# A change to a kernel

A Trainium2 kernel in Tile. Each change is traced through the code before it is run; then its result is given, and at the end why.

## The kernel

This version passes the check below.

~~~python
from contextlib import ExitStack
import concourse.bass as bass
import concourse.tile as tile
from concourse import mybir
from concourse.masks import make_identity
from concourse._compat import with_exitstack
F32 = mybir.dt.float32
F32R = mybir.dt.float32r
BF16 = mybir.dt.bfloat16
I32 = mybir.dt.int32
U16 = mybir.dt.uint16
AF = mybir.ActivationFunctionType
ALU = mybir.AluOpType
AX = mybir.AxisListType
P = 128
HEADS = 8
HD = 32
GROUP = 4
N_KINDS = 4
EPS = 1e-5
SLOPE = 0.2
NEG_INF = -9000000000000000.0
MASKED = -1e30
BY_BLOCKS = (0, 1, 4, 5)
def place_of(h):
    return (h // 2 % 2) * P + (h // 4) * 2 * HD + (h % 2) * HD
FLOOR = 1e28
def by_chunk(place):
    return place.rearrange("p (c n) -> p c n", n=P)
@with_exitstack
def gnn_kernel(
    ctx: ExitStack,
    tc: tile.TileContext,
    x: bass.AP,
    adj: bass.AP,
    wq: bass.AP,
    bq: bass.AP,
    wk: bass.AP,
    bk: bass.AP,
    wv: bass.AP,
    bv: bass.AP,
    wo: bass.AP,
    bo: bass.AP,
    a_0: bass.AP,
    a_1: bass.AP,
    a_2: bass.AP,
    a_3: bass.AP,
    out: bass.AP,
):
    nc = tc.nc
    B, N, D = x.shape
    NT = N // P
    NC = D // P
    SCALE = HD ** (-0.5)
    HALF = 512
    NB = P // HD
    LAG = NT + 1
    LEAD = NT + 1
    KEY_STEPS = (6, 9, 10, 13, 16, 20, 22, 24)
    KEPT = LAG + 1
    const = ctx.enter_context(tc.tile_pool(name="const", bufs=1))
    graph = ctx.enter_context(tc.tile_pool(name="graph", bufs=2))
    keys = ctx.enter_context(tc.tile_pool(name="keys", bufs=1))
    work = ctx.enter_context(tc.tile_pool(name="work", bufs=2))
    ptp = ctx.enter_context(tc.tile_pool(name="ptp", bufs=7))
    dram = ctx.enter_context(tc.tile_pool(name="dram", bufs=2, space=bass.MemoryType.DRAM))
    small = ctx.enter_context(tc.tile_pool(name="small", bufs=4))
    ps_s = ctx.enter_context(tc.tile_pool(name="ps_s", bufs=1, space=bass.MemoryType.PSUM))
    ps_tr = ctx.enter_context(tc.tile_pool(name="ps_tr", bufs=2, space=bass.MemoryType.PSUM))
    ps_acc = ctx.enter_context(tc.tile_pool(name="ps_acc", bufs=2, space=bass.MemoryType.PSUM))
    banks = [ps_acc.tile([P, 2, D], F32, tag=f"acc{i}", name=f"acc{i}", bufs=1) for i in range(2)]
    sums_place, brief, early, late = (banks[i // 2][:, i % 2, :] for i in range(4))
    sides = [ps_s.tile([P, N], F32, tag=f"s{i}", name=f"s{i}") for i in range(2)]
    ident = const.tile([P, P], F32, name="ident")
    make_identity(nc, ident)
    less_half = const.tile([P, 1], F32, name="less_half")
    nc.vector.memset(less_half, -0.5)
    bq_t = const.tile([P, NC], F32, name="bq_t")
    bk_t = const.tile([P, NC], F32, name="bk_t")
    a_t = const.tile([P, NC, N_KINDS], F32, name="a_t")
    bv_t = const.tile([P, D], F32, name="bv_t")
    bo_t = const.tile([P, D], F32, name="bo_t")
    def load_biases():
        with nc.allow_non_contiguous_dma(reason="a few hundred elements, once"):
            nc.sync.dma_start(out=bq_t, in_=bq.rearrange("(c p) -> p c", p=P))
            nc.sync.dma_start(out=bk_t, in_=bk.rearrange("(c p) -> p c", p=P))
            for k, a in enumerate((a_0, a_1, a_2, a_3)):
                nc.sync.dma_start(out=a_t[:, :, k], in_=a.rearrange("(c p) o -> p (c o)", p=P))
        for i in range(2):
            nc.sync.dma_start(
                out=bv_t[:, i * P : (i + 1) * P].rearrange("p (r d) -> p r d", r=2),
                in_=bv.rearrange("(r i d) -> i r d", i=2, r=2)[i].partition_broadcast(P),
            )
        nc.sync.dma_start(out=bo_t, in_=bo.partition_broadcast(P))
    weight_rows = {}
    def load_weights():
        for w, name in ((wk, "wkT"), (wq, "wqT"), (wv, "wvT"), (wo, "woT")):
            weight_rows[name] = work.tile([P, NC, D], F32, tag="p", name=f"{name}_rows", bufs=4)
            nc.sync.dma_start(out=weight_rows[name], in_=w.rearrange("(c p) f -> p c f", p=P))
    def transposed_weight(name):
        rows = weight_rows[name]
        wt = const.tile([P, NC, D], F32, name=name)
        tr = ps_tr.tile([P, 4, P], F32, tag="tr", name=f"{name}_tr")
        for fc in range(NC):
            for oc in range(NC):
                nc.tensor.transpose(tr[:, fc * NC + oc, :], rows[:, oc, fc * P : (fc + 1) * P], ident)
        if name == "wvT":
            for fc in range(NC):
                nc.vector.tensor_copy(
                    wt[:, fc].rearrange("p (i r d) -> p r i d", i=2, r=2),
                    tr[:, fc * NC : (fc + 1) * NC].rearrange("p r (i d) -> p r i d", i=2),
                )
        else:
            nc.vector.tensor_copy(wt.rearrange("p c f -> p (c f)"), tr.rearrange("p c f -> p (c f)"))
        return wt
    def norm_of(mv):
        g = nc.gpsimd
        n = mv.shape[1]
        def place(name, dtype=F32):
            if n <= 4:
                return small.tile([P, 4], dtype, tag=name, name=name)[:, :n]
            places.append(name)
            return many[:, len(places) * n - n : len(places) * n].bitcast(dtype)
        places = []
        if n > 4:
            many = work.tile([P, D], F32, tag="ot", name="many", bufs=1)
        ve = place("ve")
        g.tensor_scalar(ve, mv[:, :, 1], EPS, None, ALU.add)
        half = place("half")
        g.tensor_scalar(half, ve, -0.5, None, ALU.mult)
        first = place("first", I32)
        g.tensor_scalar(first, ve.bitcast(I32), -0.5, float(0x5F3759DF), ALU.mult, ALU.add)
        r = place("r")
        g.tensor_copy(r, first.bitcast(F32))
        for _ in range(3):
            sq = place("sq")
            g.tensor_tensor(sq, r, r, ALU.mult)
            g.tensor_tensor(sq, sq, half, ALU.mult)
            g.tensor_scalar(sq, sq, 1.5, None, ALU.add)
            g.tensor_tensor(r, r, sq, ALU.mult)
        shift = place("shift")
        g.tensor_tensor(shift, mv[:, :, 0], r, ALU.mult)
        g.tensor_scalar(shift, shift, -1.0, None, ALU.mult)
        return r, shift
    def stats_place(n):
        if n > 4:
            return work.tile([P, n, nc.vector.BN_AGGR_DIM], F32, tag="oT", name="mv", bufs=1)
        return small.tile([P, 4, nc.vector.BN_AGGR_DIM], F32, tag="mv", name="mv")[:, :n, :]
    def stats_of(xt, mv):
        st = small.tile([P, nc.vector.BN_STATS_DIM], F32, tag="bnst")
        nc.vector.bn_stats(out=st, in_=xt)
        nc.vector.bn_aggr(out=mv, in_=st)
    qds, kds, vs, keysets, weights = {}, {}, {}, {}, {}
    class Piece:
        def __init__(self, b, first, n=1):
            self.b, self.first, self.n = b, first, n
            self.cols = slice(first * P, (first + n) * P)
            self.projected, self.halved, self.again, self.queries = [], [], [], []
            self.tags = ("xin", "h0", "hT", "halves", "hTm") if n == 1 else ("pT", "pT", "qt", "p", "blocks")
        def buffer(self, i, shape, dtype=F32):
            tag = self.tags[i]
            if tag == "pT":
                return ptp.tile(shape, dtype, tag=tag, name=tag)
            bufs = {"p": 4, "blocks": 3, "halves": 4, "qt": 2, "xin": 2}.get(tag, 1)
            return work.tile(shape, dtype, tag=tag, name=tag, bufs=bufs)
        def load(self, queue=nc.gpsimd):
            self.x = self.buffer(0, [P, self.n, D])
            queue.dma_start(
                out=self.x, in_=x[self.b, self.cols, :].rearrange("(t p) d -> p t d", p=P)
            )
        def stats(self):
            mv = stats_place(self.n)
            for t in range(self.n):
                stats_of(self.x[:, t, :], mv[:, t, :])
            self.norm = norm_of(mv)
        def normed(self):
            r, shift = self.norm
            self.h = self.buffer(1, [P, self.n, D])
            for t in range(self.n):
                nc.scalar.activation(
                    self.h[:, t, :], self.x[:, t, :], AF.Relu,
                    bias=shift[:, t : t + 1], scale=r[:, t : t + 1],
                )
        def turn(self):
            self.hT = self.buffer(2, [P, NC, self.n * P])
            self.hTm = self.buffer(4, [P, NC, self.n * P])
            for c in range(NC):
                if self.n > 1:
                    tr = ps_tr.tile([P, self.n, P], F32, tag="tr", name="trn0")
                elif c == 0:
                    tr = by_chunk(late)
                for t in range(self.n):
                    nc.tensor.transpose(
                        tr[:, c if self.n == 1 else t, :], self.h[:, t, c * P : (c + 1) * P], ident
                    )
                if self.n > 1:
                    nc.scalar.copy(self.hT[:, c, :], tr.rearrange("p t n -> p (t n)"))
                    nc.vector.tensor_copy(
                        self.hTm[:, c, :].rearrange("p (t k b) -> p t k b", t=self.n, b=NB),
                        tr.rearrange("p t (b k) -> p t k b", b=NB),
                    )
            self.h_ps = tr
        def turned(self):
            nc.scalar.copy(self.hT, self.h_ps)
            nc.scalar.copy(
                self.hTm.rearrange("p c (k b) -> p c k b", b=NB),
                self.h_ps.rearrange("p c (b k) -> p c k b", b=NB),
            )
        def project(self, which, oc):
            wT, bias = ((weights["wkT"], bk_t), (weights["wqT"], bq_t))[which]
            b, w = self.b, self.n * P
            if b not in kds:
                kds[b] = dram.tile([NC, P, 2, 2, N], F32, tag="kd", name=f"kd_{b}")
            if b not in qds and which == 1:
                qds[b] = dram.tile([NT, NC, P, 2, 2, P], F32, tag="qd", name=f"qd_{b}")
            if self.n > 1:
                ps = ps_tr.tile([P, w], F32, tag="tr", name="proj")
            else:
                ps = (late, early)[which][:, oc * P : (oc + 1) * P]
            for fc in range(NC):
                nc.tensor.matmul(
                    ps,
                    lhsT=wT[:, fc, oc * P : (oc + 1) * P],
                    rhs=(self.hT, self.hTm)[which][:, fc, :],
                    start=(fc == 0),
                    stop=(fc == NC - 1),
                )
            self.projected.append((which, oc, ps, bias))
        def high(self):
            which, oc, ps, bias = self.projected.pop(0)
            halves = self.buffer(3, [P, 2 * self.n * P], F32R)
            order = "p (w t n) -> p w t n" if which == 0 else "p (t w n) -> p w t n"
            parts = halves.rearrange(order, w=2, n=P)
            ps = ps.rearrange("p (t n) -> p t n", n=P)
            nc.scalar.activation(parts[:, 0], ps, AF.Identity, bias=bias[:, oc : oc + 1])
            self.halved.append((which, oc, ps, bias, halves, parts))
        def split(self):
            which, oc, ps, bias, halves, parts = self.halved.pop(0)
            nc.vector.scalar_tensor_tensor(
                parts[:, 1], ps, bias[:, oc : oc + 1], parts[:, 0].bitcast(F32), ALU.add, ALU.subtract
            )
            halves = halves.bitcast(F32)
            if which == 0:
                self.write_keys(oc, halves, nc.sync, 0)
                if self.n > 1:
                    self.write_keys(oc, halves, nc.scalar, 1)
                self.again.append((oc, halves))
            elif self.n > 1:
                to = qds[self.b][self.first : self.first + self.n, oc]
                for twice in range(2):
                    (nc.sync, nc.scalar)[twice].dma_start(
                        out=to[:, :, twice].rearrange("t p w n -> p t (w n)"),
                        in_=halves.rearrange("p (t x) -> p t x", t=self.n),
                    )
            else:
                self.queries.append((oc, halves))
        def write_queries(self):
            for oc, halves in self.queries:
                nc.sync.dma_start(
                    out=qds[self.b][self.first, oc].rearrange("p u w n -> p u (w n)"),
                    in_=halves.unsqueeze(1).to_broadcast([P, 2, 2 * P]),
                )
        def write_keys(self, oc, halves, queue, twice):
            queue.dma_start(
                out=kds[self.b][oc, :, :, twice, self.cols],
                in_=halves.rearrange("p (w n) -> p w n", w=2),
            )
        def write_again(self):
            while self.again:
                oc, halves = self.again.pop(0)
                self.write_keys(oc, halves, nc.gpsimd, 1)
        def values(self):
            b = self.b
            if b not in vs:
                vs[b] = graph.tile([P, NT, D], F32, tag="v", name=f"v_{b}")
            for t in range(self.n):
                ps = late if self.n == 1 else ps_tr.tile([P, D], F32, tag="tr", name="vproj")
                self.vproj = ps
                for i, hT in enumerate((self.hTm, self.hT)):
                    for fc in range(NC):
                        nc.tensor.matmul(
                            ps[:, i * P : (i + 1) * P],
                            lhsT=hT[:, fc, t * P : (t + 1) * P],
                            rhs=weights["wvT"][:, fc, i * P : (i + 1) * P],
                            start=(fc == 0),
                            stop=(fc == NC - 1),
                        )
                if self.n > 1:
                    self.biased(t)
        def biased(self, t=0):
            nc.vector.tensor_tensor(vs[self.b][:, self.first + t, :], self.vproj, bv_t, ALU.add)
    def load_key(b, h):
        kt = keys.tile([P, N], F32R, tag=f"k{h}", name=f"k{h}_{b}")
        c, r = divmod(h, GROUP)
        (nc.sync, nc.gpsimd)[b > 0].dma_start(
            out=kt.bitcast(F32),
            in_=kds[b][c, r * HD : (r + 1) * HD].rearrange("d w u n -> (d w u) n"),
        )
        keysets.setdefault(b, {})[h] = kt
    def mixed(rows):
        return rows.rearrange("(b k) n -> k b n", b=NB)
    def in_order(rows):
        return rows.rearrange("(k b) n -> b k n", b=NB)
    def blocks_of(p):
        blocks = work.tile([P, NB, NT, HD], F32, tag="blocks", bufs=3)
        nc.vector.transpose(blocks.rearrange("p b j q -> p j b q"), p)
        return blocks.rearrange("p b j q -> p b (j q)")
    def placed(blocks, pT):
        for a in range(NB):
            nc.sync.dma_start(
                out=pT[:, a * NT * HD : (a + 1) * NT * HD], in_=blocks[a * HD : (a + 1) * HD]
            )
        return pT.rearrange("p (a j q) -> p j a q", a=NB, j=NT)
    h1s, x1ds, masks = {}, {}, {}
    h1T = const.tile([P, NC, N], F32, name="h1T")
    mirror = const.tile([P, NT // 2, NT // 2, P], F32, name="mirror")
    def mirrored(t, first, end):
        half = NT // 2
        if t >= half:
            return [mirror[:, first - t - 1 : end - t - 1, t - half, :]]
        places = []
        for j in range(first, min(end, half)):
            row, at = (half - 1, t) if j == half - 1 else (half - 2, t + j - 1)
            places.append(mirror[:, row, at : at + 1, :])
        if end > half:
            places.append(mirror[:, t, max(first, half) - half : end - half, :])
        return places
    def mirrored_block(t, j):
        return mirrored(t, j, j + 1)[0][:, 0, :]
    kinds_seen = const.tile([P, B * NT], F32, name="kinds_seen")
    class Attend:
        def __init__(self, b, t):
            self.b, self.t = b, t
            self.rows = slice(t * P, (t + 1) * P)
            self.probs, self.turned = {}, {}
        def load_queries(self):
            self.qt = work.tile([P, HEADS, P], F32R, tag="qt")
            q = qds[self.b][self.t].rearrange("c (r d) u w n -> (d u w) (c r) n", d=HD)
            nc.sync.dma_start(out=self.qt.bitcast(F32), in_=q)
        def load(self):
            self.adj = work.tile([P, N], I32, tag="adj", bufs=1)
            (nc.gpsimd if self.b + self.t else nc.sync).dma_start(
                out=self.adj, in_=mixed(adj[self.b, self.rows, :])
            )
        def load_nodes(self):
            self.xb = work.tile([P, D], F32, tag="xb", bufs=1)
            nc.gpsimd.dma_start(out=self.xb, in_=mixed(x[self.b, self.rows, :]))
        def mask(self):
            nc.gpsimd.tensor_scalar(self.neg, self.adj, 0.0, MASKED, ALU.is_equal, ALU.mult)
            self.sums = small.tile([P, HEADS], F32, tag="sums")
        def add_bias(self):
            nc.gpsimd.tensor_tensor(self.xb, self.xb, bo_t, ALU.add)
        def flag(self):
            i = self.b * NT + self.t
            self.neg = work.tile([P, N], BF16, tag="neg", bufs=KEPT)
            masks[self.b, self.t] = self.neg
            nc.scalar.activation(
                self.neg, self.adj, AF.Square, bias=less_half, accum_out=kinds_seen[:, i : i + 1]
            )
        def scores(self, h):
            self.ps = sides[h in (3, 5, 7)]
            for nh in range(N // HALF):
                cols = slice(nh * HALF, (nh + 1) * HALF)
                nc.tensor.matmul(
                    self.ps[:, cols],
                    lhsT=self.qt[:, h, :],
                    rhs=keysets[self.b][h][:, cols],
                    start=True,
                    stop=True,
                )
        def softmax_max(self, h):
            p = work.tile([P, N], F32, tag="p", bufs=4)
            nmx = small.tile([P, 1], F32, tag="nmx")
            nc.vector.tensor_tensor_reduce(
                out=p, in0=sides[h in (3, 5, 7)], in1=self.neg, scale=-SCALE, scalar=FLOOR,
                op0=ALU.add, op1=ALU.min, accum_out=nmx,
            )
            self.probs[h] = (p, nmx)
        def softmax_exp(self, h):
            p, nmx = self.probs[h]
            nc.scalar.activation(p, p, AF.Exp, bias=nmx, scale=-1.0, accum_out=self.sums[:, h : h + 1])
        def turn(self, h, half):
            if half == 0:
                self.turned[h] = ptp.tile([P, NT, P], F32, tag="pT", name="pT")
            turn_half(self.probs[h][0], self.turned[h], half)
        def turn_blocks(self, h):
            self.blocks = blocks_of(self.probs[h][0])
        def place_blocks(self, h):
            self.turned[h] = placed(self.blocks, ptp.tile([P, N], F32, tag="pT", name="pT"))
        def reciprocals(self):
            rec = small.tile([P, HEADS], F32, tag="rec")
            nc.vector.tensor_scalar(rec, self.sums, 1e-30, None, ALU.max)
            nc.vector.reciprocal(rec, rec)
            self.wide = work.tile([P, HEADS, HD], F32, tag="wide", bufs=1)
            nc.gpsimd.tensor_copy(self.wide, rec.unsqueeze(2).to_broadcast([P, HEADS, HD]))
        def turn_reciprocals(self):
            self.rec_ps = by_chunk(brief)
            for g in range(NC):
                heads = self.wide[:, g * GROUP : (g + 1) * GROUP, :]
                nc.tensor.transpose(self.rec_ps[:, g, :], heads.rearrange("p g d -> p (g d)"), ident)
        def turned_reciprocals(self):
            self.recT = work.tile([P, NC, P], F32, tag="recT", bufs=1)
            nc.scalar.copy(self.recT, self.rec_ps)
        def combine(self, g):
            for j in range(NT):
                for r in range(GROUP):
                    h = g * GROUP + r
                    nc.tensor.matmul(
                        sums_place[r * HD : (r + 1) * HD, g * P : (g + 1) * P],
                        lhsT=vs[self.b][:, j, place_of(h) : place_of(h) + HD],
                        rhs=self.turned[h][:, j],
                        start=(j == 0),
                        stop=(j == NT - 1),
                    )
        def combined(self):
            self.oT = work.tile([P, NC, P], F32, tag="oT", bufs=1)
            nc.vector.tensor_tensor(self.oT, by_chunk(sums_place), self.recT, ALU.mult)
        def output(self):
            self.y = late
            for g in range(NC):
                nc.tensor.matmul(
                    self.y, lhsT=self.oT[:, g, :], rhs=weights["woT"][:, g, :], start=(g == 0), stop=(g == NC - 1)
                )
        def residual(self):
            self.x1 = work.tile([P, D], F32, tag="x1", bufs=1)
            nc.vector.tensor_tensor(self.x1, self.y, self.xb, ALU.add)
        def keep(self):
            if self.t == 0:
                x1ds[self.b] = dram.tile([N, D], F32, tag=f"x1d{self.b}", name=f"x1d_{self.b}", bufs=1)
            nc.sync.dma_start(out=x1ds[self.b][self.rows, :], in_=self.x1)
        def normed(self):
            if self.t == 0:
                h1s[self.b] = graph.tile([P, NT, D], F32, tag="h1", name=f"h1_{self.b}")
            r, shift = self.norm
            nc.scalar.activation(
                h1s[self.b][:, self.t, :], self.x1, AF.Relu, bias=shift[:, 0:1], scale=r[:, 0:1]
            )
        def turn_normed(self):
            tr = by_chunk(early)
            for c in range(NC):
                nc.tensor.transpose(tr[:, c, :], h1s[self.b][:, self.t, c * P : (c + 1) * P], ident)
            self.h1_ps = tr
        def turned_normed(self):
            nc.scalar.copy(
                h1T[:, :, self.rows].rearrange("p c (b k) -> p c b k", b=NB),
                self.h1_ps.rearrange("p c (k b) -> p c b k", b=NB),
            )
    def norms(tile_0, piece):
        both = [(a, x) for a, x in ((tile_0, tile_0 and tile_0.x1), (piece, piece and piece.x[:, 0, :])) if a]
        if both:
            mv = stats_place(len(both))
            for i, (_, xt) in enumerate(both):
                stats_of(xt, mv[:, i, :])
            r, shift = norm_of(mv)
            for i, (a, _) in enumerate(both):
                a.norm = r[:, i : i + 1], shift[:, i : i + 1]
    def turn_half(p, pT, half, copy=nc.scalar.copy):
        tr = ps_tr.tile([P, 4, P], F32, tag="tr", name="trp")
        for j in range(4):
            jj = half * 4 + j
            nc.tensor.transpose(tr[:, j, :], p[:, jj * P : (jj + 1) * P], ident)
        copy(pT[:, half * 4 : half * 4 + 4, :], tr)
    class Edges:
        def __init__(self, b, t, last=False):
            self.b, self.t, self.last = b, t, last
            self.rows = slice(t * P, (t + 1) * P)
            self.side = sides[t % 2 if last else 1]
            self.tags = {"sel": ("p", 4), "pT1": ("pT", 7)} if last else {}
            if last and t % 2:
                self.tags |= {"ha": ("hT", 1), "x1b": ("x1", 1)}
        def buffer(self, tag, shape):
            tag, bufs = self.tags.get(tag, (tag, 1))
            return (ptp if tag in ("pT", "pT1") else work).tile(shape, F32, tag=tag, name=tag, bufs=bufs)
        def prepare(self):
            self.ha = self.buffer("ha", [P, NC, P])
            for c in range(NC):
                nc.gpsimd.tensor_scalar(
                    self.ha[:, c].rearrange("p (k b) -> p k b", b=NB),
                    h1T[:, c, self.rows].rearrange("p (b k) -> p k b", b=NB),
                    a_t[:, c, 0:1], 0.0, ALU.mult, ALU.add,
                )
        def score(self, nh):
            first, end = nh * NT // 2, (nh + 1) * NT // 2
            for j in range(first, min(end, self.t)):
                block = self.side[:, j * P : (j + 1) * P]
                nc.tensor.transpose(
                    block.rearrange("p (b k) -> p k b", b=NB), mirrored_block(j, self.t), ident
                )
            cols = slice(max(first, self.t) * P, end * P)
            if self.t < end:
                for c in range(NC):
                    nc.tensor.matmul(
                        self.side[:, cols],
                        lhsT=self.ha[:, c, :],
                        rhs=h1T[:, c, cols],
                        start=(c == 0),
                        stop=(c == NC - 1),
                    )
        def keep(self, nh):
            first, end = max(nh * NT // 2, self.t + 1), (nh + 1) * NT // 2
            for place in mirrored(self.t, first, end) if first < end else ():
                width = place.shape[1]
                blocks = self.side[:, first * P : (first + width) * P]
                nc.scalar.copy(
                    place.rearrange("p j (k b) -> p j k b", b=NB),
                    blocks.rearrange("p (j b k) -> p j k b", b=NB, k=HD),
                )
                first += width
        def softmax_max(self):
            self.sel = self.buffer("sel", [P, N])
            self.top = small.tile([P, 1], F32, tag="top")
            nc.vector.tensor_tensor_reduce(
                out=self.sel, in0=self.side, in1=masks[self.b, self.t], scale=-SLOPE, scalar=3e38,
                op0=ALU.add, op1=ALU.min, accum_out=self.top,
            )
        def leak(self):
            if self.last:
                self.nmx = small.tile([P, 1], F32, tag="nmx1")
                for to, y in ((self.nmx, self.top), (self.sel, self.sel)):
                    nc.vector.scalar_tensor_tensor(to, y, 1 / SLOPE, y, ALU.mult, ALU.min)
                return
            g = nc.gpsimd
            less = small.tile([P, 1], F32, tag="less1")
            g.tensor_scalar(less, self.top, 0.0, 1 / SLOPE - 1, ALU.min, ALU.mult)
            self.nmx = small.tile([P, 1], F32, tag="nmx1")
            g.tensor_tensor(self.nmx, self.top, less, ALU.add)
            part = N // 4
            for i in range(4):
                sel = self.sel[:, i * part : (i + 1) * part]
                less = work.tile([P, part], F32, tag="less", bufs=1)
                g.tensor_scalar(less, sel, 0.0, 1 / SLOPE - 1, ALU.min, ALU.mult)
                g.tensor_tensor(sel, sel, less, ALU.add)
        def softmax_exp(self):
            self.total = small.tile([P, 1], F32, tag="total")
            nc.scalar.activation(
                self.sel, self.sel, AF.Exp, bias=self.nmx, scale=-1.0, accum_out=self.total
            )
        def load_nodes(self):
            self.x1 = self.buffer("x1b", [P, D])
            nc.gpsimd.dma_start(out=self.x1, in_=x1ds[self.b][self.rows, :])
        def turn_blocks(self):
            self.blocks = blocks_of(self.sel)
        def place_blocks(self):
            self.pT = placed(self.blocks, self.buffer("pT1", [P, N]))
        def gather(self, half):
            for j in range(half * NT // 2, (half + 1) * NT // 2):
                for a in range(NB):
                    nc.tensor.matmul(
                        sums_place[a * HD : (a + 1) * HD, :], lhsT=self.pT[:, j, a], rhs=h1s[self.b][:, j, :],
                        start=(j == 0), stop=(j == NT - 1),
                    )
        def store(self):
            rec = small.tile([P, 1], F32, tag="rec1")
            nc.vector.reciprocal(rec, self.total)
            ot = work.tile([P, D], F32, tag="ot", bufs=1)
            nc.vector.scalar_tensor_tensor(ot, sums_place, rec, self.x1, ALU.mult, ALU.add)
            nc.sync.dma_start(out=mixed(out[self.b, self.rows, :]), in_=ot)
    def layer_1_of_kinds(b):
        h1 = graph.tile([P, NT, D], F32, tag="h1", name=f"h1g_{b}")
        for t in range(NT):
            rows = slice(t * P, (t + 1) * P)
            xt = work.tile([P, D], F32, tag="x1", bufs=1)
            nc.sync.dma_start(out=xt, in_=in_order(x1ds[b][rows, :]))
            mv = stats_place(1)
            stats_of(xt, mv[:, 0, :])
            r, shift = norm_of(mv)
            nc.scalar.activation(h1[:, t, :], xt, AF.Relu, bias=shift[:, 0:1], scale=r[:, 0:1])
            tr = by_chunk((early, brief)[t % 2])
            for c in range(NC):
                nc.tensor.transpose(tr[:, c, :], h1[:, t, c * P : (c + 1) * P], ident)
            nc.scalar.copy(h1T[:, :, rows], tr)
        for t in range(NT):
            rows = slice(t * P, (t + 1) * P)
            at = work.tile([P, N], I32, tag="adj", bufs=1)
            nc.sync.dma_start(out=at, in_=adj[b, rows, :])
            xt = work.tile([P, D], F32, tag="x1b", bufs=1)
            nc.sync.dma_start(out=xt, in_=in_order(x1ds[b][rows, :]))
            code = work.tile([P, N], BF16, tag="neg", bufs=KEPT)
            nc.gpsimd.tensor_scalar(code, at, 5.0, 0.0, ALU.min, ALU.max)
            sel = work.tile([P, N], F32, tag="sel", bufs=1)
            nc.vector.memset(sel, NEG_INF)
            for k in range(N_KINDS):
                ha = work.tile([P, NC, P], F32, tag="ha", bufs=1)
                for c in range(NC):
                    nc.gpsimd.tensor_scalar(
                        ha[:, c], h1T[:, c, rows], a_t[:, c, k : k + 1], 0.0, ALU.mult, ALU.add
                    )
                is_k = work.tile([P, N], U16, tag="neg", bufs=KEPT)
                nc.vector.tensor_scalar(is_k, code, float(k + 1), None, ALU.is_equal)
                e = sides[k % 2]
                for nh in range(N // HALF):
                    cols = slice(nh * HALF, (nh + 1) * HALF)
                    for c in range(NC):
                        nc.tensor.matmul(
                            e[:, cols], lhsT=ha[:, c, :], rhs=h1T[:, c, cols],
                            start=(c == 0), stop=(c == NC - 1),
                        )
                nc.vector.copy_predicated(sel, is_k, e)
            nc.vector.scalar_tensor_tensor(sel, sel, SLOPE, sel, ALU.mult, ALU.max)
            nmx = small.tile([P, 1], F32, tag="nmx1")
            nc.vector.tensor_reduce(nmx, sel, AX.X, ALU.max, negate=True)
            total = small.tile([P, 1], F32, tag="total")
            nc.scalar.activation(sel, sel, AF.Exp, bias=nmx, scale=1.0, accum_out=total)
            pT = ptp.tile([P, NT, P], F32, tag="pT1", name="pT1g", bufs=1)
            for half in range(2):
                turn_half(sel, pT, half)
            o = late
            for j in range(NT):
                nc.tensor.matmul(o, lhsT=pT[:, j, :], rhs=h1[:, j, :], start=(j == 0), stop=(j == NT - 1))
            rec = small.tile([P, 1], F32, tag="rec1")
            nc.vector.reciprocal(rec, total)
            ot = work.tile([P, D], F32, tag="ot", bufs=1)
            nc.vector.scalar_tensor_tensor(ot, o, rec, xt, ALU.mult, ALU.add)
            nc.sync.dma_start(out=out[b, rows, :], in_=ot)
    def attend_of(s):
        return Attend(*divmod(s, NT)) if 0 <= s < B * NT else None
    def edges_of(s):
        s -= LAG
        return Edges(*divmod(s, NT), s >= (B - 1) * NT) if 0 <= s < B * NT else None
    def piece_of(s):
        s += LEAD
        return Piece(*divmod(s, NT)) if s < B * NT else None
    with tc.manual_schedule():
        first = [Piece(0, 0, 4), Piece(0, 4, 4)]
        piece_was, piece_next = Piece(1, 0), piece_of(0)
        now, nxt = attend_of(0), attend_of(1)
        for piece in first:
            piece.load(nc.sync)
        load_weights()
        piece_was.load(nc.sync)
        now.load()
        load_biases()
        piece_next.load(nc.sync)
        mv = stats_place(NT)
        for piece in first:
            for t in range(piece.n):
                stats_of(piece.x[:, t, :], mv[:, piece.first + t, :])
        r, shift = norm_of(mv)
        for piece in first:
            piece.norm = tuple(a[:, piece.first : piece.first + piece.n] for a in (r, shift))
            piece.normed()
        for name in ("wkT", "wqT", "wvT", "woT"):
            weights[name] = transposed_weight(name)
        piece_was.stats()
        for piece in first:
            piece.turn()
        for which in range(2):
            for piece in first:
                for oc in range(NC):
                    piece.project(which, oc)
                    piece.high()
                    piece.split()
            if which == 0:
                for h in range(HEADS):
                    load_key(0, h)
        now.load_queries()
        piece_was.normed()
        now.flag()
        now.mask()
        nxt.load()
        for piece in first:
            piece.values()
        piece, edge, edge_was = piece_next, None, None
        piece.stats()
        piece_was.turn()
        piece_was.turned()
        for oc in range(NC):
            piece_was.project(0, oc)
            piece_was.high()
        gone = was = None
        for s in range(B * NT + 1):
            b, t = divmod(s, NT)
            def load_keys(h, end):
                if t == NT - 1 and b + 1 < B and 2 * h + end in KEY_STEPS:
                    load_key(b + 1, KEY_STEPS.index(2 * h + end))
                if t == 0 and 0 < b < B and 2 * (HEADS + h) + end in KEY_STEPS:
                    load_key(b, KEY_STEPS.index(2 * (HEADS + h) + end))
            nxt2, edge_nxt, piece_nxt = attend_of(s + 2), edges_of(s + 1), piece_of(s + 1)
            for h in range(HEADS):
                ending, eh = (now, h - 1) if h >= 1 else (was, HEADS - 1)
                turning, th = (now, h - 2) if h >= 2 else (was, HEADS + h - 2)
                load_keys(h, 0)
                if now:
                    now.scores(h)
                if h == 0 and piece_was:
                    piece_was.split()
                if h == 1 and piece_was:
                    piece_was.split()
                if h == 2 and edge:
                    edge.softmax_max()
                if h == 5:
                    if was:
                        was.residual()
                    norms(was, piece_nxt)
                if h == 6 and edge_was:
                    edge_was.gather(1)
                if h == 6 and piece_was:
                    piece_was.split()
                    piece_was.split()
                    piece_was.write_queries()
                if now:
                    now.softmax_max(h)
                if h == 6 and edge_was:
                    edge_was.store()
                if ending:
                    ending.softmax_exp(eh)
                if h == 1 and gone:
                    gone.turned_normed()
                if h in (1, 2) and edge:
                    edge.keep(h - 1)
                if h == 3:
                    if piece_was:
                        piece_was.project(1, 0)
                        piece_was.project(1, 1)
                    if was:
                        was.combine(1)
                    if piece_was:
                        piece_was.biased()
                    if was:
                        was.combined()
                if turning and th in BY_BLOCKS:
                    turning.turn_blocks(th)
                    turning.place_blocks(th)
                elif turning:
                    turning.turn(th, 0)
                    turning.turn(th, 1)
                if h == 0:
                    if piece_was:
                        piece_was.write_again()
                    if edge:
                        edge.score(0)
                    if gone:
                        gone.turn_normed()
                    if edge_was:
                        edge_was.turn_blocks()
                        edge_was.place_blocks()
                if h == 1:
                    if edge:
                        edge.score(1)
                    if was:
                        was.reciprocals()
                    if piece_nxt:
                        piece_nxt.load()
                    if piece_was:
                        piece_was.write_again()
                if h == 2:
                    if nxt:
                        nxt.flag()
                        nxt.mask()
                    if piece_was:
                        piece_was.values()
                    if was:
                        was.turn_reciprocals()
                        was.turned_reciprocals()
                        was.add_bias()
                    if edge_was:
                        edge_was.load_nodes()
                if h == 3:
                    if nxt:
                        nxt.load_queries()
                    if edge:
                        edge.leak()
                if h == 4:
                    if was:
                        was.output()
                    if piece:
                        piece.normed()
                    if edge_nxt:
                        edge_nxt.prepare()
                    if nxt2:
                        nxt2.load()
                if h == 5:
                    if edge_was:
                        edge_was.gather(0)
                    if piece:
                        piece.turn()
                    if piece_was:
                        piece_was.high()
                        piece_was.high()
                    if piece:
                        piece.turned()
                if h == 6:
                    if edge:
                        edge.softmax_exp()
                    if was:
                        was.keep()
                    if now:
                        now.load_nodes()
                    if piece:
                        piece.project(0, 0)
                        piece.project(0, 1)
                if h == 7:
                    if now:
                        now.combine(0)
                    if piece:
                        piece.high()
                        piece.high()
                    if was:
                        was.normed()
                load_keys(h, 1)
            gone, was, now, nxt = was, now, nxt, nxt2
            edge_was, edge = edge, edge_nxt
            piece_was, piece = piece, piece_nxt
        gone.turn_normed()
        gone.turned_normed()
        tiles = [edge_was, edge] + [edges_of(B * NT + LAG - NT + t) for t in range(1, NT)]
        for i in range(1, len(tiles) + 2):
            edge = tiles[i] if i < len(tiles) else None
            if edge:
                edge.score(0)
                edge.score(1)
            if i <= len(tiles):
                tiles[i - 1].turn_blocks()
                tiles[i - 1].place_blocks()
            if i >= 3:
                tiles[i - 3].store()
            if i >= 2:
                tiles[i - 2].load_nodes()
            if edge:
                edge.keep(0)
                edge.keep(1)
                edge.softmax_max()
                edge.leak()
                edge.softmax_exp()
            if i + 1 < len(tiles):
                tiles[i + 1].prepare()
            if i >= 2:
                tiles[i - 2].gather(0)
                tiles[i - 2].gather(1)
        tiles[-1].store()
        seen = small.tile([P, B], F32, tag="seen", bufs=1)
        nc.vector.tensor_reduce(seen, kinds_seen.rearrange("p (b t) -> p b t", t=NT), AX.X, ALU.max)
        turned = ps_tr.tile([B, P], F32, tag="tr", name="seenT")
        nc.tensor.transpose(turned, seen, ident)
        most = small.tile([B, 1], F32, tag="most", bufs=1)
        nc.vector.tensor_reduce(most, turned, AX.X, ALU.max)
        row = ps_tr.tile([1, B], F32, tag="tr", name="row")
        nc.tensor.transpose(row, most, ident[:B, :B])
        top = small.tile([1, B + 1], F32, tag="tops", bufs=1)
        nc.vector.tensor_copy(top[:, :B], row)
        nc.vector.tensor_reduce(top[:, B : B + 1], top[:, :B], AX.X, ALU.max)
        other = small.tile([1, B + 1], I32, tag="other", bufs=1)
        nc.vector.tensor_scalar(other, top, N / 4 + 1.0, None, ALU.is_gt)
    def found(i):
        return nc.values_load(
            other[0:1, i : i + 1], min_val=0, max_val=1,
            skip_runtime_bounds_check_because="the result of a comparison is 0 or 1",
        )
    with tc.If(found(B) > 0):
        for b in range(B):
            with tc.If(found(b) > 0):
                layer_1_of_kinds(b)
_INS = [
    "x", "adj",
    "L0_gnn_Wq", "L0_gnn_bq", "L0_gnn_Wk", "L0_gnn_bk", "L0_gnn_Wv", "L0_gnn_bv", "L0_gnn_Wo", "L0_gnn_bo",
    "L1_gnn_a_0", "L1_gnn_a_1", "L1_gnn_a_2", "L1_gnn_a_3",
]
def kernel(**inputs):
    import numpy as np
    import concourse.bacc as bacc
    from concourse.bass_utils import run_bass_kernel_spmd
    nc = bacc.Bacc("TRN2", target_bir_lowering=False, num_devices=1)
    arrays, args = {}, []
    for name in _INS:
        a = np.ascontiguousarray(inputs[name])
        arrays[f"in_{name}"] = a
        args.append(nc.dram_tensor(f"in_{name}", a.shape, mybir.dt.from_np(a.dtype), kind="ExternalInput").ap())
    shape = inputs["x"].shape
    args.append(nc.dram_tensor("out_0", shape, F32, kind="ExternalOutput").ap())
    with tile.TileContext(nc) as tc:
        gnn_kernel(tc, *args)
    r = run_bass_kernel_spmd(nc, [arrays], core_ids=[0])
    return r.results[0]["out_0"]
~~~

## The check

Each version is built for the chip and then run in the instruction-level simulator with its race detector on. The run must end, and the outputs must be finite and agree with the reference within bounds. A version can fail by a data race, a semaphore race, a deadlock, NaN or inf, wrong values, a read of memory that it has not written, or a refusal by the build. The simulator fills memory that was never written with NaN and refuses most reads of bytes that still belong to an earlier tile. Tile gives a tile its slot at its first write; tiles of one tag take their slots in the order in which the code first writes them, while other ready work may be reordered; a deadlock over slots is found when the kernel is built. The race detector takes semaphore waits and drains, with what follows from them, as order. Queue order serves between TensorE's matmuls and transposes, except in the row-tile case below; on another engine it does not order a compute instruction's write after an earlier compute instruction's read, whatever the distance. It also counts as data races, when nothing orders them, two engines on one PSUM bank and 32-partition quadrant, reads included; two matmuls from different row tiles of one tiling mode into one bank and quadrant; and two Pool instructions in which different Q7 cores both read or both write the same 16 partitions, the cores being counted from each operand's start partition. A wait on an engine's compute instruction covers its earlier compute instructions. Most reads of SBUF or PSUM bytes last written under another tensor's name are refused, padding included.

## Change 1, to the kernel above

~~~diff
--- before.py
+++ after.py
@@ -161,7 +161,7 @@
             tag = self.tags[i]
             if tag == "pT":
                 return ptp.tile(shape, dtype, tag=tag, name=tag)
-            bufs = {"p": 4, "blocks": 3, "halves": 4, "qt": 2, "xin": 2}.get(tag, 1)
+            bufs = {"p": 4, "blocks": 3, "halves": 2 if self.n == 1 else 4, "qt": 2, "xin": 2}.get(tag, 1)
             return work.tile(shape, dtype, tag=tag, name=tag, bufs=bufs)
         def load(self, queue=nc.gpsimd):
             self.x = self.buffer(0, [P, self.n, D])
@@ -254,6 +254,22 @@
                     )
             else:
                 self.queries.append((oc, halves))
+        def raised(self, which):
+            self.full = work.tile([P, NC, P], F32, tag="full", name="full", bufs=1)
+            for _ in range(NC):
+                _, oc, ps, bias = self.projected.pop(0)
+                nc.scalar.activation(self.full[:, oc], ps, AF.Identity, bias=bias[:, oc : oc + 1])
+        def halve(self, which):
+            halves = self.buffer(3, [P, NC, 2, P], F32R)
+            nc.gpsimd.tensor_copy(halves[:, :, 0], self.full)
+            nc.gpsimd.tensor_tensor(halves[:, :, 1], self.full, halves[:, :, 0].bitcast(F32), ALU.subtract)
+            places = [(oc, halves[:, oc].bitcast(F32).rearrange("p w n -> p (w n)")) for oc in range(NC)]
+            if which == 0:
+                for oc, place in places:
+                    self.write_keys(oc, place, nc.sync, 0)
+                self.again = places
+            else:
+                self.queries = places
         def write_queries(self):
             for oc, halves in self.queries:
                 nc.sync.dma_start(
@@ -358,7 +374,7 @@
                 self.neg, self.adj, AF.Square, bias=less_half, accum_out=kinds_seen[:, i : i + 1]
             )
         def scores(self, h):
-            self.ps = sides[h in (3, 5, 7)]
+            self.ps = sides[h in (4, 6)]
             for nh in range(N // HALF):
                 cols = slice(nh * HALF, (nh + 1) * HALF)
                 nc.tensor.matmul(
@@ -372,7 +388,7 @@
             p = work.tile([P, N], F32, tag="p", bufs=4)
             nmx = small.tile([P, 1], F32, tag="nmx")
             nc.vector.tensor_tensor_reduce(
-                out=p, in0=sides[h in (3, 5, 7)], in1=self.neg, scale=-SCALE, scalar=FLOOR,
+                out=p, in0=sides[h in (4, 6)], in1=self.neg, scale=-SCALE, scalar=FLOOR,
                 op0=ALU.add, op1=ALU.min, accum_out=nmx,
             )
             self.probs[h] = (p, nmx)
@@ -513,23 +529,20 @@
                 out=self.sel, in0=self.side, in1=masks[self.b, self.t], scale=-SLOPE, scalar=3e38,
                 op0=ALU.add, op1=ALU.min, accum_out=self.top,
             )
+        def bend(self):
+            if not self.last:
+                self.less = work.tile([P, N], F32, tag="blocks", name="less", bufs=3)
+                nc.scalar.activation(self.less, self.sel, AF.Relu, scale=1 - 1 / SLOPE)
         def leak(self):
+            self.nmx = small.tile([P, 1], F32, tag="nmx1")
             if self.last:
-                self.nmx = small.tile([P, 1], F32, tag="nmx1")
                 for to, y in ((self.nmx, self.top), (self.sel, self.sel)):
                     nc.vector.scalar_tensor_tensor(to, y, 1 / SLOPE, y, ALU.mult, ALU.min)
-                return
-            g = nc.gpsimd
-            less = small.tile([P, 1], F32, tag="less1")
-            g.tensor_scalar(less, self.top, 0.0, 1 / SLOPE - 1, ALU.min, ALU.mult)
-            self.nmx = small.tile([P, 1], F32, tag="nmx1")
-            g.tensor_tensor(self.nmx, self.top, less, ALU.add)
-            part = N // 4
-            for i in range(4):
-                sel = self.sel[:, i * part : (i + 1) * part]
-                less = work.tile([P, part], F32, tag="less", bufs=1)
-                g.tensor_scalar(less, sel, 0.0, 1 / SLOPE - 1, ALU.min, ALU.mult)
-                g.tensor_tensor(sel, sel, less, ALU.add)
+            else:
+                less = small.tile([P, 1], F32, tag="less1")
+                nc.gpsimd.tensor_scalar(less, self.top, 0.0, 1 / SLOPE - 1, ALU.min, ALU.mult)
+                nc.gpsimd.tensor_tensor(self.nmx, self.top, less, ALU.add)
+                nc.gpsimd.tensor_tensor(self.sel, self.sel, self.less, ALU.subtract)
         def softmax_exp(self):
             self.total = small.tile([P, 1], F32, tag="total")
             nc.scalar.activation(
@@ -666,7 +679,7 @@
         piece_was.turned()
         for oc in range(NC):
             piece_was.project(0, oc)
-            piece_was.high()
+        piece_was.raised(0)
         gone = was = None
         for s in range(B * NT + 1):
             b, t = divmod(s, NT)
@@ -683,9 +696,7 @@
                 if now:
                     now.scores(h)
                 if h == 0 and piece_was:
-                    piece_was.split()
-                if h == 1 and piece_was:
-                    piece_was.split()
+                    piece_was.halve(0)
                 if h == 2 and edge:
                     edge.softmax_max()
                 if h == 5:
@@ -695,8 +706,6 @@
                 if h == 6 and edge_was:
                     edge_was.gather(1)
                 if h == 6 and piece_was:
-                    piece_was.split()
-                    piece_was.split()
                     piece_was.write_queries()
                 if now:
                     now.softmax_max(h)
@@ -704,14 +713,14 @@
                     edge_was.store()
                 if ending:
                     ending.softmax_exp(eh)
-                if h == 1 and gone:
+                if h == 1 and edge:
+                    edge.keep(0)
+                if h == 2 and gone:
                     gone.turned_normed()
-                if h in (1, 2) and edge:
-                    edge.keep(h - 1)
+                if h == 2 and edge:
+                    edge.bend()
+                    edge.keep(1)
                 if h == 3:
-                    if piece_was:
-                        piece_was.project(1, 0)
-                        piece_was.project(1, 1)
                     if was:
                         was.combine(1)
                     if piece_was:
@@ -730,11 +739,13 @@
                     if edge:
                         edge.score(0)
                     if gone:
-                        gone.turn_normed()
+                        gone.normed()
                     if edge_was:
                         edge_was.turn_blocks()
                         edge_was.place_blocks()
                 if h == 1:
+                    if gone:
+                        gone.turn_normed()
                     if edge:
                         edge.score(1)
                     if was:
@@ -744,25 +755,31 @@
                     if piece_was:
                         piece_was.write_again()
                 if h == 2:
-                    if nxt:
-                        nxt.flag()
-                        nxt.mask()
                     if piece_was:
                         piece_was.values()
                     if was:
                         was.turn_reciprocals()
+                    if piece_was:
+                        piece_was.project(1, 0)
+                        piece_was.project(1, 1)
+                    if was:
                         was.turned_reciprocals()
                         was.add_bias()
                     if edge_was:
                         edge_was.load_nodes()
+                    if edge:
+                        edge.leak()
                 if h == 3:
                     if nxt:
                         nxt.load_queries()
-                    if edge:
-                        edge.leak()
+                        nxt.flag()
+                        nxt.mask()
                 if h == 4:
                     if was:
                         was.output()
+                    if piece_was:
+                        piece_was.raised(1)
+                        piece_was.halve(1)
                     if piece:
                         piece.normed()
                     if edge_nxt:
@@ -774,9 +791,6 @@
                         edge_was.gather(0)
                     if piece:
                         piece.turn()
-                    if piece_was:
-                        piece_was.high()
-                        piece_was.high()
                     if piece:
                         piece.turned()
                 if h == 6:
@@ -793,14 +807,12 @@
                     if now:
                         now.combine(0)
                     if piece:
-                        piece.high()
-                        piece.high()
-                    if was:
-                        was.normed()
+                        piece.raised(0)
                 load_keys(h, 1)
             gone, was, now, nxt = was, now, nxt, nxt2
             edge_was, edge = edge, edge_nxt
             piece_was, piece = piece, piece_nxt
+        gone.normed()
         gone.turn_normed()
         gone.turned_normed()
         tiles = [edge_was, edge] + [edges_of(B * NT + LAG - NT + t) for t in range(1, NT)]
@@ -820,6 +832,7 @@
                 edge.keep(0)
                 edge.keep(1)
                 edge.softmax_max()
+                edge.bend()
                 edge.leak()
                 edge.softmax_exp()
             if i + 1 < len(tiles):
~~~

### Trace

Step 1. The diff in order.
- `buffer`: tag "halves" goes from 4 to 2 slots for n == 1.
- `raised`: new "full" tile [128,2,128] F32, one slot. ACT reads the projection's PSUM.
- `halve`: Pool writes a "halves" tile [128,2,2,128] F32R, then sets `again` or `queries`.
- `scores`, `softmax_max`: side 1 is used for heads 4 and 6 instead of 3, 5 and 7.
- `bend`, `leak`: a Relu on ACT into tag "blocks" (3 slots), then one Pool subtract. Tag "less" goes.
- Prologue: `raised(0)` replaces `high`.
- Loop: `halve(0)` at h 0; the splits go; `keep(0)` at h 1; `turned_normed` at h 2; `bend` and `keep(1)` at h 2; `project(1,·)` at h 2; `gone.normed` at h 0; `turn_normed` at h 1; `leak` at h 2; `flag` and `mask` at h 3; `raised(1)` and `halve(1)` at h 4; `raised(0)` at h 7.
- Tail: `gone.normed()` is added before `turn_normed`, and `bend` is added.

Step 2. Space. "halves" was 4 × 1 KiB and is now 2 × 2 KiB. "full" adds 1 KiB, and "less" (256 F32, 1 KiB, one slot) is gone. The new "less" tile under "blocks" is 4 KiB, the size of [P,4,8,32] F32. The net change is zero. For n == 4, `tags[3]` is "p" with 4 slots, unchanged.

Step 3. Does `halve` read anything unwritten or illegal? `raised` pops two entries and writes `full[:, 0]` and `full[:, 1]`. The Pool instructions then touch only SBUF, which respects the rule in the Trainium skill's PSUM page that GpSimd has no PSUM access. Every operand starts at partition 0 and spans 128, so each Q7 core keeps its own 16 partitions. Whether Pool's F32R write rounds as ACT's does is not settled by the printed lines. `places` gives [P,256] pieces, which `write_keys` splits back as (w n). That matches the old layout.

Step 4. Slots of "halves" and "full". In step s, `halve(0)` at h 0 takes one slot, released by the DMAs at h 0. `halve(1)` at h 4 takes the other, released by `write_queries` at h 6. "full" is written at h 7, read at h 0, written at h 4 and read at h 4. No cycle appears.

Step 5. Arithmetic of `leak`. The old form is y + 4·min(y,0). `bend` gives Relu(-4y) = -4·min(y,0), and the subtract gives the same sum. `bend` is emitted after `edge.softmax_max` at h 2, so `sel` is written. For `last` edges `bend` does nothing and `leak` uses the DVE path. `self.less` precedes `turn_blocks(0)` at h 2, and its release waits only on the Pool subtract of that same h 2, before the block at h 6 needs the slot.

Step 6. PSUM. Bank acc1 holds `early` and `late`. `early` takes `turn_normed` (h 1), is read by `turned_normed` (h 2), takes `project(1)` (later in h 2) and is read by `raised(1)` (h 4). `late` takes `values` (h 2), `biased` (h 3), `output` (h 4), `residual` (h 5), `turn` and `turned` (h 5), `project(0)` (h 6) and `raised(0)` (h 7). Each accumulation group closes before the next start in that bank. In acc0, `gather(0)` at h 5 and `gather(1)` at h 6 have no other start between them. Side 1 is used by the edge from h 0 to `keep(1)` at h 2, and next by head 4.

Step 7. `flag` at h 3. "neg" has KEPT = 10 slots, and the tile of s+1 takes the one of s-9. `edge.softmax_max` of tile s-9 comes at h 2, before it. `nxt2.load` at h 4 follows `flag` and `mask`, so the single "adj" slot is read first.

Step 8. `gone.normed` at h 0. It reads `x1` of tile s-2, written at h 5 of step s-1. The next `x1` is written at h 5 of step s. `norm` sits in 4-slot tags and is one call old. `h1s` gets its tile before `turn_normed` at h 1.

Step 9. Does `edge.score` still find `h1T` complete? `h1T` columns of tile u are written by `turned_normed`, when `gone` is u, that is in step u+2. `LAG = NT + 1` = 9 with N = 1024 and NT = 8, so edge tile e is in step e+9. At s = 9, `edge` is tile 0 and `gone` is tile 7.
Old order: h 0 has `turn_normed`; h 1 has `turned_normed`, and only then, in the later block, `edge.score(1)`.
New order: at h 1 the block runs `gone.turn_normed()` and then `edge.score(1)`. `gone.turned_normed()` stands under `if h == 2 and gone:`.

Step 10. The range read. For t = 0, nh = 1: first = 4, end = 8, cols = 512:1024. The matmul takes `rhs=h1T[:, c, cols]`, which includes columns 896:1024, the columns of tile 7. Is there an earlier writer? `turned_normed` wrote tiles 0 to 6 in steps 2 to 8, columns 0:896. `h1T` is a const tile with no memset, and `layer_1_of_kinds` comes after the loop. So those 128 columns have no writer before the read at s = 9, h 1. A dependency tracker makes the later write wait for this read, never the reverse.

Step 11. Other batches. At s = 17, edge tile 8 reads the same columns, which hold batch 0's tile 7: wrong data, but later. For edge tiles t ≥ 1 the columns are in place. The tail's `gone` is tile B·NT-1, turned before the first `last` edge scores, so the last batch is sound.

Step 12. Consequence at s = 9. The never-written columns hold NaN. Were the read let through, they would enter `sides[1][:, 896:1024]`, then `softmax_max`, `mirror` through `keep(1)`, and the outputs of batch 0. This holds on every schedule, since it is fixed by the program order of read and write.

Step 13. Weighing. The F32R rounding on Pool is only an open point, and the stale columns of later batches are met afterwards. The certain first fault is the matmul of `edge.score(1)` at s = 9 reading `h1T` columns 896:1024 before anything wrote them. The forecast is a read of never-written memory.

Verdict before the run: it reads memory that it has not written, or goes out of bounds (chance of passing: 4 in 100).

### Result

The version read memory that it had not written, or went out of bounds.

~~~text
RuntimeError: Attempt to read data for sbuf tensor h1T_100 (id: 13) accessed memory that's partially uninitialized
~~~

## Trying a fix

Steps 9 and 10 found this: the partially uninitialized `h1T_100` is `h1T`, whose columns 896:1024 `edge.score(1)` reads at s = 9. The copy must precede it, and `softmax_max` pins `score(1)` before h 2, so `turned_normed` moves. The tail already keeps that order.

~~~diff
--- before.py
+++ after.py
@@ -716,6 +716,4 @@
                 if h == 1 and edge:
                     edge.keep(0)
-                if h == 2 and gone:
-                    gone.turned_normed()
                 if h == 2 and edge:
                     edge.bend()
@@ -747,4 +745,5 @@
                     if gone:
                         gone.turn_normed()
+                        gone.turned_normed()
                     if edge:
                         edge.score(1)
~~~

With the copy between the transposes and `score(1)`, tile 7 is in `h1T` at s = 9, and likewise at s = 17. `early` is read before `project(1)` starts at h 2, and no slot count changes. TensorE waits for ScalarE there, but nothing in that copy waits for `score(1)`, so no cycle forms. What remains is what the first fault may hide: Pool's F32R write in `halve`, and the values it gives. That looks the smaller risk. Chance of passing: 82 in 100.

The patched version passed the check.

The run bears out the cause and the new order; it does not test step 11's stale columns apart, and the patched version was not run on a chip. The fault is cured, not hidden. "likewise at s = 17" holds inside the loop only for B of 3 or more, and B is not printed. Given up: the copy's deferral to h 2. Another order: leave the copy at h 2, put `score(1)` after it, and move the readers of `score(1)`, `bend` and `leak` to h 3.

## Why change 1 failed

Rule, from the check's text: memory must be written before it is read. A dependency tracker can only make a later write wait for an earlier read. Before the change, `turned_normed` was emitted at h 1 ahead of the block that holds `edge.score(1)`, so the newest tile's columns were always in place.

A chip would be harmed too: by the code, tile 0 of batch 0 would score against whatever SBUF held, likely giving wrong outputs (not run).

The trace in hindsight. The forecast was right, and steps 9 and 10 decided it. The counts recompute: 4 × 1 KiB against 2 × 2 KiB for "halves", ten "neg" slots so tile s+1 takes that of s-9, and the factor 4 in `leak`. Step 11's read at s = 17 lies inside the loop only for B of 3 or more, and B is not printed; the patched version scores after `turned_normed` there too. The result settles the first fault. The doubt on Pool's F32R write in step 3 is lifted only for the simulator, since the patched version keeps it.

To carry over. When a writer of a persistent tile moves later in a software-pipelined loop, find the trip where a reader needs the newest columns, here tile 0 against tile 7, and compare the program order of that write and read.
